# A change to a kernel

A Trainium2 kernel in Tile for eight cores. Each change is traced through the code before it is run; then its result is given, and at the end why.

## The inputs

From the reference program:

~~~python
kernel_name = 'mk_seq_preln_d2_jaxref_r8_156705'
~~~

The reference program's inputs, by name, type and shape, before any split over the cores:

~~~text
L0_attn_x: bfloat16 [2, 512, 512]
L0_attn_Wq: bfloat16 [512, 512]
L0_attn_Wk: bfloat16 [512, 128]
L0_attn_Wv: bfloat16 [512, 128]
L0_attn_Wo: bfloat16 [512, 512]
L0_ffn_w1q: bfloat16 [1376, 128]
L0_ffn_a1: bfloat16 [2, 512]
L0_ffn_b1: bfloat16 [1376, 2]
L0_ffn_w3q: bfloat16 [1376, 128]
L0_ffn_a3: bfloat16 [2, 512]
L0_ffn_b3: bfloat16 [1376, 2]
L0_ffn_w2q: bfloat16 [512, 344]
L0_ffn_a2: bfloat16 [2, 1376]
L0_ffn_b2: bfloat16 [512, 2]
L1_attn_wq: bfloat16 [512, 4096]
L1_attn_wk: bfloat16 [512, 1024]
L1_attn_wv: bfloat16 [512, 1024]
L1_attn_wo: bfloat16 [4096, 512]
L1_ffn_w_gate_up: bfloat16 [2752, 512]
L1_ffn_w_down: bfloat16 [512, 1376]
~~~

## The kernel

This version passes the check below. Parts that the changes do not touch are left out, as marked.

~~~python
import numpy as np
import ml_dtypes
import concourse.bass as bass
from concourse import mybir
A = mybir.AluOpType
AF = mybir.ActivationFunctionType
BF = mybir.dt.bfloat16
F32 = mybir.dt.float32
NPBF = ml_dtypes.bfloat16
ALL8 = ("core_a", "core_b", "hbm")
GROUPS = [list(range(8))]
NEG = -1.0e30
EPS = 1e-5
KO = [0, 512, 896, 1152]
def input_shard_spec():
    return {
        "L0_attn_x": ("core_a", None, None),
        "L1_attn_wq": (None, ALL8),
        "L1_attn_wk": (None, ALL8),
        "L1_attn_wv": (None, ALL8),
        "L1_ffn_w_gate_up": (ALL8, None),
        "L1_ffn_w_down": (ALL8, None),
    }
def _tables():
# ... lines 25 to 29 left out
    HD = 128
# ... lines 31 to 36 left out
    f1 = sc[:, None] * t[None, :]
# ... lines 38 to 58 left out
def kernel(tc, ins, outs):
    nc = tc.nc
    out = outs[0]
    T = _tables()
    d_rope0 = nc.inline_tensor(T["rope0"], name="rope0_tab")
    d_own = nc.inline_tensor(T["own"], name="own_tab")
    d_msk = nc.inline_tensor(T["msk"], name="msk_tab")
# ... lines 66 to 69 left out
    with ExitStack() as es:
        es.enter_context(nc.allow_low_precision(reason="bf16 operands, fp32 accumulation"))
        es.enter_context(nc.allow_non_contiguous_dma(reason="tiny lora factors"))
        P = es.enter_context(tc.sbuf_pool(name="persist", bufs=1))
        W = es.enter_context(tc.sbuf_pool(name="work", bufs=2))
# ... lines 75 to 78 left out
        def pA():
            return psA.tile([128, 512], F32, name="pA")
        def pB():
            return psB.tile([128, 512], F32, name="pB")
        def pC():
            return psC.tile([128, 512], F32, name="pC")
        def pCb():
            return psC.tile([128, 1024], BF, name="pC")
        def pP():
            return psP.tile([128, 512], F32, name="pP")
        def pPb():
            return psP.tile([128, 1024], BF, name="pP")
        pid = nc.partition_id()
        xb = P.tile([128, 4, 512], BF, name="xb", tag="e0")
        xo = P.tile([128, 512], BF, name="xo")
        cst = P.tile([128, 384], BF, name="cst")
        ident, A32, mask1 = cst[:, 0:128], cst[:, 128:256], cst[:, 256:384]
# ... lines 96 to 99 left out
        wkv = P.tile([128, 4, 256], BF, name="wkv")
        nc.sync.dma_start(out=wkv[:, :, 0:128], in_=ins["L0_attn_Wk"].rearrange("(c p) d -> p c d", p=128))
        nc.scalar.dma_start(out=wkv[:, :, 128:256], in_=ins["L0_attn_Wv"].rearrange("(c p) d -> p c d", p=128))
        rope0 = P.tile([128, 4, 32], F32, name="rope0")
        nc.sync.dma_start(out=rope0[:], in_=d_rope0.rearrange("(i p) f -> p i f", p=128))
        wq0 = P.tile([128, 4, 512], BF, name="wq0", tag="e2")
        nc.sync.dma_start(out=wq0[:], in_=ins["L0_attn_Wq"].rearrange("(c p) d -> p c d", p=128))
        ropeo = P.tile([128, 32], F32, name="ropeo")
        nc.gpsimd.dma_start(out=ropeo[:], in_=d_own[bass.ds(pid * 128, 128), :])
        mt0 = P.tile([128, 512], BF, name="mt0")
        maskB = mt0[:, 384:512]
        nc.gpsimd.dma_start(out=maskB, in_=d_msk[bass.ds(pid * 128, 128), :])
        wgu_s = P.tile([128, 3, 512], BF, name="wgu_s", tag="k3")
        wgu = ins["L1_ffn_w_gate_up"]
        nc.sync.dma_start(out=wgu_s[:, 0:2, :], in_=wgu[0:256, :].rearrange("(t p) d -> p t d", p=128))
        nc.sync.dma_start(out=wgu_s[0:88, 2, :], in_=wgu[256:344, :])
        wd_s = P.tile([64, 1376], BF, name="wd_s", tag="k4")
        nc.sync.dma_start(out=wd_s[:], in_=ins["L1_ffn_w_down"][:, :])
        w13 = P.tile([128, 2, 11, 128], BF, name="w13", tag="e5")
        for g, nm in enumerate(("L0_ffn_w1q", "L0_ffn_w3q")):
            nc.sync.dma_start(out=w13[:, g, 0:10, :], in_=ins[nm][0:1280, :].rearrange("(t p) d -> p t d", p=128))
            nc.sync.dma_start(out=w13[0:96, g, 10, :], in_=ins[nm][1280:1376, :])
        w2s = P.tile([128, 4, 344], BF, name="w2s")
# ... lines 123 to 126 left out
        wo0 = P.tile([128, 4, 512], BF, name="wo0", tag="e3")
# ... lines 128 to 130 left out
        a13 = P.tile([4, 512], BF, name="a13")
        for g, (na, nb) in enumerate((("L0_ffn_a1", "L0_ffn_b1"), ("L0_ffn_a3", "L0_ffn_b3"))):
            nc.sync.dma_start(out=a13[2 * g : 2 * g + 2, :], in_=ins[na][:, :])
        a2s = P.tile([2, 1376], BF, name="a2s")
        b2t = P.tile([128, 512], BF, name="b2t")
# ... lines 136 to 138 left out
        wq1 = P.tile([128, 4, 512], BF, name="wq1")
        nc.sync.dma_start(out=wq1[:], in_=ins["L1_attn_wq"].rearrange("(c p) d -> p c d", p=128))
        wkv1 = P.tile([128, 4, 256], BF, name="wkv1")
        nc.sync.dma_start(out=wkv1[:, :, 0:128], in_=ins["L1_attn_wk"].rearrange("(c p) d -> p c d", p=128))
        nc.sync.dma_start(out=wkv1[:, :, 128:256], in_=ins["L1_attn_wv"].rearrange("(c p) d -> p c d", p=128))
        cs1 = P.tile([128, 2, 512], BF, name="cs1")
        nc.sync.dma_start(out=cs1[:], in_=d_cs1.rearrange("p (c t) -> p c t", c=2))
        wo1t = P.tile([128, 32, 512], BF, name="wo1t")
        wov = ins["L1_attn_wo"].rearrange("(h p) n -> p h n", p=128)
        def wo1(hd):
            return wo1t[:, hd, :]
        half = P.tile([128, 4], F32, name="half")
        nc.vector.memset(half[:], -0.5)
        Kp = P.tile([128, 4, 8, 32], BF, name="Kp", tag="k0")
        nc.vector.memset(Kp[:], 0.0)
        nc.vector.memset(Kp[:, :, :, 16:17], -1.0)
        Qp = P.tile([128, 2, 4, 4, 32], BF, name="Qp", tag="k1")
        nc.vector.memset(Qp[:], 0.0)
        mp = P.tile([128, 2, 4, 128], BF, name="mp", tag="k2")
        nc.gpsimd.memset(mp[:], 0.0)
        Va = P.tile([128, 4, 8, 17], BF, name="Va")
        nc.gpsimd.memset(Va[:, :, :, 16:17], 1.0)
        nc.gpsimd.memset(mt0[:, 0:384], 0.0)
        mt1 = P.tile([128, 512], BF, name="mt1")
        Va1 = P.tile([128, 2, 4, 128], BF, name="Va1")
        def layernorm(src, dst):
            st = W.tile([128, 6], F32, name="st", bufs=4)
            mv = W.tile([128, 2], F32, name="mv", bufs=4)
            rs = W.tile([128, 1], F32, name="rs", bufs=4)
            nc.vector.bn_stats(out=st[:], in_=src)
            nc.vector.bn_aggr(out=mv[:], in_=st[:])
            nc.vector.tensor_scalar(rs[:], mv[:, 1:2], EPS, None, op0=A.add)
            nc.gpsimd.tensor_tensor(rs[:], rs[:], half[:, 0:1], op=A.pow)
            nc.vector.tensor_scalar(dst, src, mv[:, 0:1], rs[:], op0=A.subtract, op1=A.mult)
        def transpose4(src, dst, eng):
            pt = pCb()
            for c in range(4):
                nc.tensor.transpose(pt[:, c * 128 : (c + 1) * 128], src[:, c * 128 : (c + 1) * 128], ident)
            pv = pt[:, 0:512].rearrange("p (c t) -> p c t", c=4)
            if eng == "v":
                nc.vector.tensor_copy(dst, pv)
            else:
                nc.scalar.copy(dst, pv)
        def warm(n, lhsT, rhs):
            wf = psP.tile([128, 512], F32, name="pP")
            for _ in range(n):
                nc.tensor.matmul(wf[:], lhsT=lhsT, rhs=rhs, start=True, stop=True)
        zt = P.tile([128, 512], BF, name="zt", tag="e4")
        nc.vector.memset(zt[:], 0.0)
        warm(18, zt[:, 0:128], zt[:])
        xT = P.tile([128, 4, 512], BF, name="xT", tag="e1")
        xoT = P.tile([128, 4, 128], BF, name="xoT")
        KT = [P.tile([128, 512], BF, name=f"KT{g}") for g in range(2)]
        QT = [P.tile([128, 4, 4, 32], BF, name=f"QT{g}") for g in range(2)]
        QTa = [P.tile([128, 4, 4, 32], BF, name=f"QTa{g}") for g in range(2)]
        mv0 = P.tile([128, 4, 2], F32, name="mv0")
        rs0 = P.tile([128, 4], F32, name="rs0")
        for i2 in range(2):
            for i in (2 * i2, 2 * i2 + 1):
                st = W.tile([128, 6], F32, name="st", bufs=4)
# ... lines 199 to 203 left out
        for i2 in range(2):
            kv = pA()
            for ii in range(2):
                i = 2 * i2 + ii
                xn = W.tile([128, 512], BF, name="xn", tag="xn", bufs=5)
                nc.vector.tensor_scalar(xn[:], xb[:, i, :], mv0[:, i, 0:1], rs0[:, i : i + 1], op0=A.subtract, op1=A.mult)
                transpose4(xn, xT[:, :, i * 128 : (i + 1) * 128], "s")
                for c in range(4):
                    nc.tensor.matmul(kv[:, ii * 256 : ii * 256 + 256], lhsT=xT[:, c, i * 128 : (i + 1) * 128], rhs=wkv[:, c, :], start=(c == 0), stop=(c == 3))
            kvv = kv[:].rearrange("p (i v k d) -> p i v k d", i=2, v=2, k=8)
            t1 = W.tile([128, 512], F32, name="rt1", tag="f32", bufs=4)
            t2 = W.tile([128, 512], F32, name="rt2", tag="f32", bufs=4)
# ... lines 216 to 234 left out
        t1 = W.tile([128, 512], F32, name="rt1", tag="f32", bufs=4)
        t2 = W.tile([128, 512], F32, name="rt2", tag="f32", bufs=4)
# ... lines 237 to 240 left out
        for g in range(2):
            qd = Qp[:, g].rearrange("p h s d -> p s h d")
            w1 = t1v[:, 16 * g : 16 * g + 16, :].rearrange("p (s h) d -> p s h d", h=4)
            w2 = t2v[:, 16 * g : 16 * g + 16, :].rearrange("p (s h) d -> p s h d", h=4)
            nc.vector.tensor_tensor(qd[..., 0:8], w1[..., 0:8], w2[..., 8:16], op=A.add)
            nc.vector.tensor_tensor(qd[..., 8:16], w1[..., 8:16], w2[..., 0:8], op=A.add)
        b13 = P.tile([128, 2, 1376], BF, name="b13", tag="e0")
        nc.gpsimd.memset(b13[:], 0.0)
        for g, nb in enumerate(("L0_ffn_b1", "L0_ffn_b3")):
            nc.sync.dma_start(out=b13[2 * g : 2 * g + 2, g, :], in_=ins[nb].rearrange("f c -> c f"))
        u4 = P.tile([128, 128], BF, name="u4")
        u2 = P.tile([128, 128], BF, name="u2")
        nc.gpsimd.memset(u4[:], 0.0)
        nc.gpsimd.memset(u2[:], 0.0)
        nc.gpsimd.memset(mt1[:, 0:384], 0.0)
        nc.gpsimd.tensor_copy(mt1[:, 384:512], mask1)
        for g in range(2):
            pt = pCb()
# ... lines 259 to 262 left out
            for h in range(4):
                nc.tensor.transpose(pq[:, h * 128 : (h + 1) * 128], Qp[:, g, h, :, :], ident)
            nc.vector.tensor_copy(
                QT[g][:].rearrange("p i h r -> p h i r"),
                pq[:, 0:512].rearrange("p (h i r) -> p h i r", h=4, i=4),
            )
        def gather(dst, src, pattern):
            with tc.collective(replica_groups=GROUPS, shared_outs=[dst], sems=1) as cc:
                (recv,) = cc.sems
                n = cc.remote_dma_broadcast_einops(dst, src, remote_sem=recv, repeat=pattern)
                cc.wait_inc(recv, n, acquire=[dst])
        cn = P.tile([128, 4, 8, 16], BF, name="cn")
        for g in range(2):
            for i in range(4):
                N = (i + 1) * 128
                for s in range(4):
                    sp = pA()
                    nc.tensor.matmul(sp[:, 0:N], lhsT=QT[g][32 * s : 32 * s + 32, i, :, :], rhs=KT[g][32 * s : 32 * s + 32, 0:N], start=True, stop=True)
                    scr = W.tile([128, 512], BF, name="scr")
                    nc.vector.tensor_tensor_reduce(
                        out=scr[:, 0:N], in0=sp[:, 0:N], in1=mt0[:, 512 - N : 512], scale=1.0, scalar=-3.0e38,
                        op0=A.add, op1=A.max, accum_out=mp[:, g, i, 32 * s + 16 : 32 * s + 17],
                    )
# ... lines 286 to 291 left out
        pre1 = P.tile([128, 4, 344], BF, name="pre1")
        for c2 in range(2):
            pw = pPb()
            for cc in range(2):
                c = c2 * 2 + cc
                for t, M in enumerate((128, 128, 88)):
                    o = cc * 344 + t * 128
                    nc.tensor.transpose(pw[:, o : o + M], wgu_s[0:M, t, c * 128 : (c + 1) * 128], ident[0:M, 0:M])
            nc.scalar.copy(pre1[:, 2 * c2 : 2 * c2 + 2, :], pw[:, 0:688].rearrange("p (c f) -> p c f", c=2))
        pre1d = P.tile([128, 11, 64], BF, name="pre1d")
        nc.gpsimd.memset(pre1d[:, 10, :], 0.0)
        pw = pPb()
        for it in range(11):
            M = min(128, 1376 - it * 128)
            nc.tensor.transpose(pw[0:M, it * 64 : it * 64 + 64], wd_s[:, it * 128 : it * 128 + M], ident[0:64, 0:64])
        nc.scalar.mul(pre1d[:, 0:10, :], pw[:, 0:640].rearrange("p (c f) -> p c f", f=64), 0.5)
        nc.scalar.mul(pre1d[0:96, 10, :], pw[0:96, 640:704], 0.5)
        Wgu1 = P.tile([128, 4, 2752], BF, name="Wgu1")
        Wd1 = P.tile([128, 11, 512], BF, name="Wd1")
        with tc.collective(replica_groups=GROUPS, shared_outs=[Wgu1[:], Wd1[:]], sems=2) as cc:
            r1, r2 = cc.sems
            n1 = cc.remote_dma_broadcast_einops(Wgu1[:], pre1[:], remote_sem=r1, repeat="R p c f -> S p c (R f)")
            n2 = cc.remote_dma_broadcast_einops(Wd1[:], pre1d[:], remote_sem=r2, repeat="R p c f -> S p c (R f)")
            cc.wait_inc(r1, n1, acquire=[Wgu1[:]])
            cc.wait_inc(r2, n2, acquire=[Wd1[:]])
        w1T = P.tile([128, 2, 1376], BF, name="w1T")
        for g in range(2):
            for lo, hi in ((0, 8), (8, 11)):
                pw = pPb()
                for it in range(lo, hi):
                    M = min(128, 1376 - it * 128)
                    nc.tensor.transpose(pw[:, (it - lo) * 128 : (it - lo) * 128 + M], w13[0:M, g, it, :], ident[0:M, 0:M])
                n = min(hi * 128, 1376) - lo * 128
                nc.scalar.copy(w1T[:, g, lo * 128 : lo * 128 + n], pw[:, 0:n])
        w2T = P.tile([128, 3, 512], BF, name="w2T")
        pw = pPb()
        for t in range(2):
            for k in range(4):
                nc.tensor.transpose(pw[:, t * 512 + k * 128 : t * 512 + k * 128 + 128], w2s[:, k, t * 128 : t * 128 + 128], ident)
        nc.scalar.mul(w2T[:, 0:2, :], pw[:].rearrange("p (t n) -> p t n", t=2), 0.5)
        pw = pPb()
        for k in range(4):
            nc.tensor.transpose(pw[0:88, k * 128 : k * 128 + 128], w2s[:, k, 256:344], ident)
        for c in range(4):
            nc.tensor.transpose(pw[:, 512 + 4 * c : 516 + 4 * c], a13[:, c * 128 : c * 128 + 128], ident[0:4, 0:4])
        for q in range(4):
            for t, M in enumerate((128, 128, 88)):
                o = 528 + (q * 3 + t) * 2
                nc.tensor.transpose(pw[0:M, o : o + 2], a2s[:, q * 344 + t * 128 : q * 344 + t * 128 + M], ident[0:2, 0:2])
        nc.scalar.mul(w2T[0:88, 2, :], pw[0:88, 0:512], 0.5)
        aT = P.tile([128, 4, 4], BF, name="aT")
        nc.vector.tensor_copy(aT[:], pw[:, 512:528].rearrange("p (c f) -> p c f", c=4))
        a2T = P.tile([128, 4, 3, 2], BF, name="a2T")
# ... lines 345 to 349 left out
        for g in range(2):
            PTs = []
            for s in range(4):
                PT = W.tile([128, 1280], BF, name="PT0", tag="PT", bufs=4)
                PTs.append(PT)
            for kt in range(4):
                N = 512 - 128 * kt
# ... lines 357 to 370 left out
            rec = W.tile([128, 4, 4, 1], F32, name="rec0")
# ... lines 372 to 377 left out
        cT = P.tile([128, 4, 4, 32], BF, name="cT")
        nc.vector.tensor_copy(cT[:].rearrange("p h i r -> p i h r"), pt[:, 0:512].rearrange("p (i h r) -> p i h r", i=4, h=4))
        op = pC()
        for h in range(4):
            nc.tensor.matmul(op[:], lhsT=cT[:, h, :, :], rhs=wo0[:, h, :], start=(h == 0), stop=(h == 3))
        warm(7, wo0[:, 0, 0:128], cT[:])
        x1 = P.tile([128, 512], F32, name="x1")
        nc.vector.tensor_tensor(x1[:], op[:], xo[:], op=A.add)
        def ffn(xin, xout, Wg, Wu, Wd, tag):
            xn = W.tile([128, 512], BF, name="xn", tag="xn", bufs=5)
            layernorm(xin, xn[:])
            xnT = W.tile([128, 4, 128], BF, name="fxT")
            transpose4(xn, xnT[:], "v")
            hT = P.tile([128, 11, 128], BF, name="hT", tag="k4")
            for b0 in range(0, 11, 4):
                tiles = list(range(b0, min(b0 + 4, 11)))
                gp, up = pA(), pB()
                for it in tiles:
                    M = min(128, 1376 - it * 128)
                    o = (it - b0) * 128
                    for (ps, Wm) in ((gp, Wg), (up, Wu)):
                        for c in range(4):
                            nc.tensor.matmul(ps[0:M, o : o + 128], lhsT=Wm[:, c, it * 128 : it * 128 + M], rhs=xnT[:, c, :], start=(c == 0), stop=(c == 3))
                full = [it for it in tiles if it < 10]
                parts = [(128, 0, len(full) * 128, b0)]
                if 10 in tiles:
                    parts.append((96, len(full) * 128, len(full) * 128 + 128, 10))
                for (M, lo, hi, it0) in parts:
                    th = W.tile([128, 512], F32, name="th", tag="f32", bufs=4)
                    nc.scalar.activation(th[0:M, lo:hi], gp[0:M, lo:hi], AF.Tanh, scale=0.5)
                    tg = W.tile([128, 512], F32, name="tg", tag="f32", bufs=4)
                    nc.vector.scalar_tensor_tensor(tg[0:M, lo:hi], th[0:M, lo:hi], 1.0, gp[0:M, lo:hi], op0=A.add, op1=A.mult)
                    hv = hT[0:M, it0 : it0 + (hi - lo) // 128, :].rearrange("p a t -> p (a t)")
                    nc.vector.tensor_tensor(hv, tg[0:M, lo:hi], up[0:M, lo:hi], op=A.mult)
            yp = pC()
            for it in range(11):
                M = min(128, 1376 - it * 128)
                nc.tensor.matmul(yp[:], lhsT=hT[0:M, it, :], rhs=Wd[0:M, it, :], start=(it == 0), stop=(it == 10))
            nc.vector.tensor_tensor(xout, yp[:], xin, op=A.add)
        x2 = P.tile([128, 512], F32, name="x2", tag="k2")
        xn = W.tile([128, 512], BF, name="xn", tag="xn", bufs=5)
        layernorm(x1[:], xn[:])
# ... lines 420 to 422 left out
        xnT = W.tile([128, 4, 128], BF, name="fxT")
# ... lines 424 to 427 left out
        xsT = P.tile([128, 128], BF, name="xsT")
        nc.scalar.copy(xsT[:], px[:, 0:128])
        pu = pC()
        for c in range(4):
            nc.tensor.matmul(pu[0:4, 0:128], lhsT=aT[:, c, :], rhs=xnT[:, c, :], start=(c == 0), stop=(c == 3))
        nc.scalar.mul(u4[0:4, :], pu[0:4, 0:128], 0.5)
        h0 = P.tile([128, 3, 4, 128], BF, name="h0", tag="k3")
        hs = P.tile([128, 3, 128], BF, name="hs")
        for t, M in enumerate((128, 128, 88)):
            gp, up = pA(), pB()
            for q in range(4):
                o = q * 344 + t * 128
                for g, ps in ((0, gp), (1, up)):
                    nc.tensor.matmul(ps[0:M, q * 128 : q * 128 + 128], lhsT=w1T[:, g, o : o + M], rhs=xsT[:], start=True, stop=False)
                    nc.tensor.matmul(ps[0:M, q * 128 : q * 128 + 128], lhsT=b13[:, g, o : o + M], rhs=u4[:], start=False, stop=True)
            th = W.tile([128, 512], F32, name="th", tag="f32", bufs=4)
            nc.scalar.activation(th[0:M, :], gp[0:M, :], AF.Tanh, scale=0.5)
            tg = W.tile([128, 512], F32, name="tg", tag="f32", bufs=4)
            nc.vector.scalar_tensor_tensor(tg[0:M, :], th[0:M, :], 1.0, gp[0:M, :], op0=A.add, op1=A.mult)
            nc.vector.tensor_tensor(h0[0:M, t].rearrange("p q n -> p (q n)"), tg[0:M, :], up[0:M, :], op=A.mult)
            ht = W.tile([128, 2, 128], BF, name="ht")
            nc.vector.tensor_tensor(ht[0:M], h0[0:M, t, 0:2, :], h0[0:M, t, 2:4, :], op=A.add)
            nc.vector.tensor_tensor(hs[0:M, t, :], ht[0:M, 0, :], ht[0:M, 1, :], op=A.add)
        pu = pC()
        for t, M in enumerate((128, 128, 88)):
            for q in range(4):
                nc.tensor.matmul(pu[0:2, 0:128], lhsT=a2T[0:M, q, t, :], rhs=h0[0:M, t, q, :], start=(t == 0 and q == 0), stop=(t == 2 and q == 3))
        nc.scalar.mul(u2[0:2, :], pu[0:2, 0:128], 0.25)
        yp = pC()
        for t, M in enumerate((128, 128, 88)):
            nc.tensor.matmul(yp[:], lhsT=hs[0:M, t, :], rhs=w2T[0:M, t, :], start=(t == 0), stop=False)
        nc.tensor.matmul(yp[:], lhsT=u2[:], rhs=b2t[:], start=False, stop=True)
        nc.vector.tensor_tensor(x2[:], yp[:], x1[:], op=A.add)
        xn = W.tile([128, 512], BF, name="xn", tag="xn", bufs=5)
        layernorm(x2[:], xn[:])
        xs = P.tile([128, 4, 128], BF, name="xs")
        transpose4(xn, xs[:], "v")
        xg = P.tile([128, 16, 8, 32], BF, name="xg", tag="xgfin")
        xsv = xs[:].rearrange("p c (i r) -> p (c i) r", r=32)
        with tc.collective(replica_groups=GROUPS, shared_outs=[xg[:]], sems=1) as cc:
            n = cc.remote_dma_broadcast_einops(xg[:, 0:8], xsv[:, 0:8], remote_sem=cc.sems[0], repeat="R p f r -> S p f R r")
            n += cc.remote_dma_broadcast_einops(xg[:, 8:16], xsv[:, 8:16], remote_sem=cc.sems[0], repeat="R p f r -> S p f R r")
            cc.wait_inc(cc.sems[0], n, acquire=[xg[:]])
        KT1 = P.tile([128, 2, 512], BF, name="KT1", tag="k0")
        QT1t = [P.tile([128, 2, 2, 512], BF, name=f"QT1_{q}", tag=f"e{1 + q}") for q in range(2)]
        QT1 = [QT1t[h // 2][:, h % 2] for h in range(4)]
        def xview(b, c):
            return xg[:, 4 * c : 4 * c + 4, 4 * b : 4 * b + 4, :]
        def proj_rope(wsl, b, dst):
            ps = pA()
            for c in range(4):
                nc.tensor.matmul(ps[:], lhsT=wsl(c), rhs=xview(b, c), start=(c == 0), stop=(c == 3))
            qb = W.tile([128, 512], BF, name="qb", tag="qb", bufs=3)
            nc.scalar.copy(qb[:], ps[:])
            t1 = W.tile([128, 512], BF, name="qt1", bufs=3)
            t2 = W.tile([128, 512], BF, name="qt2", bufs=3)
            nc.gpsimd.tensor_tensor(t1[:], qb[:], cs1[:, 0, :], op=A.mult)
            nc.vector.tensor_tensor(t2[0:64, :], qb[64:128, :], cs1[64:128, 1, :], op=A.mult)
            nc.vector.tensor_tensor(t2[64:128, :], qb[0:64, :], cs1[0:64, 1, :], op=A.mult)
            nc.vector.tensor_tensor(dst, t1[:], t2[:], op=A.add)
        sendt = [P.tile([128, 2, 8, 128], BF, name="send01", tag="e0"), P.tile([128, 2, 8, 128], BF, name="send23", tag="e4")]
        recvt = [P.tile([128, 2, 8, 128], BF, name="recv01", tag="e3"), P.tile([128, 2, 8, 128], BF, name="recv23", tag="e5")]
        send = [sendt[h // 2][:, h % 2] for h in range(4)]
        recv = [recvt[h // 2][:, h % 2] for h in range(4)]
# ... lines 492 to 499 left out
        wop = pP()
        def wo_part(h):
            for c in range(8):
                nc.tensor.matmul(wop[:], lhsT=recv[h][:, c, :], rhs=wo1(4 * c + h), start=(h == 0 and c == 0), stop=(h == 3 and c == 7))
        with tc.collective(replica_groups=GROUPS, shared_outs=recv, sems=4) as cc:
            for h in range(4):
                for b in range(2):
                    proj_rope(lambda c: wq1[:, c, h * 128 : (h + 1) * 128], b, QT1[h][:, b, :])
            for h in range(4):
                for b in range(2):
                    nm = W.tile([128, 4], F32, name="nm", bufs=3)
                    ls = W.tile([128, 4], F32, name="ls", bufs=3)
                    PT = W.tile([128, 4, 512], BF, name="PT1", tag="PT", bufs=4)
                    for qt in range(4):
                        N = (qt + 1) * 128
                        sp = pA()
                        nc.tensor.matmul(sp[:, 0:N], lhsT=QT1[h][:, b, qt * 128 : (qt + 1) * 128], rhs=KT1[:, b, 0:N], start=True, stop=True)
                        sm = W.tile([128, 512], F32, name="sm", tag="f32", bufs=4)
# ... lines 518 to 521 left out
                        pe = W.tile([128, 512], BF, name="pe", tag="xn", bufs=5)
                        nc.scalar.activation(pe[:, 0:N], sm[:, 0:N], AF.Exp, scale=-1.0, bias=nm[:, qt : qt + 1], accum_out=ls[:, qt : qt + 1])
                        pt = psB.tile([128, 1024], BF, name="pB")
# ... lines 525 to 532 left out
                    rc = W.tile([128, 4], BF, name="rc")
# ... lines 534 to 537 left out
                    rbs = W.tile([128, 512], BF, name="rbs", tag="qb", bufs=3)
# ... lines 539 to 548 left out
                n = cc.remote_dma_broadcast_einops(recv[h], send[h], remote_sem=cc.sems[h], rearrange="R p S f -> S p R f")
                cc.wait_inc(cc.sems[h], n, acquire=[recv[h]])
                if h > 0:
                    wo_part(h - 1)
        wo_part(3)
        op = wop
        x3 = P.tile([128, 512], F32, name="x3", tag="k1")
        nc.vector.tensor_tensor(x3[:], op[:], x2[:], op=A.add)
        xf = P.tile([128, 512], BF, name="xf")
        ffn(x3[:], xf[:], Wgu1[:, :, 0:1376], Wgu1[:, :, 1376:2752], Wd1, "f1")
        fin = P.tile([128, 8, 512], BF, name="fin", tag="xgfin")
        gather(fin[:], xf[:], "R p f -> S p R f")
        outv = out[:, :, :].rearrange("b (i j r) d -> i r b j d", i=4, j=4)
        for i in range(4):
            for b in range(2):
                nc.sync.dma_start(out=outv[i, :, b], in_=fin[32 * i : 32 * i + 32, 4 * b : 4 * b + 4, :])
~~~

## The check

Each version is built for the chip and then run in the instruction-level simulator with its race detector on. The run must end, and the outputs must be finite and agree with the reference within bounds. A version can fail by a data race, a semaphore race, a deadlock, NaN or inf, wrong values, a read of memory that it has not written, or a refusal by the build. The simulator fills memory that was never written with NaN and refuses most reads of bytes that still belong to an earlier tile. Tile gives a tile its slot at its first write; tiles of one tag take their slots in the order in which the code first writes them, while other ready work may be reordered; a deadlock over slots is found when the kernel is built.

## Change 1, to the kernel above

~~~diff
--- before.py
+++ after.py
@@ -105,10 +105,24 @@
         wq0 = P.tile([128, 4, 512], BF, name="wq0", tag="e2")
         nc.sync.dma_start(out=wq0[:], in_=ins["L0_attn_Wq"].rearrange("(c p) d -> p c d", p=128))
         ropeo = P.tile([128, 32], F32, name="ropeo")
-        nc.gpsimd.dma_start(out=ropeo[:], in_=d_own[bass.ds(pid * 128, 128), :])
         mt0 = P.tile([128, 512], BF, name="mt0")
         maskB = mt0[:, 384:512]
-        nc.gpsimd.dma_start(out=maskB, in_=d_msk[bass.ds(pid * 128, 128), :])
+        half = P.tile([128, 4], F32, name="half")
+        mp = P.tile([128, 2, 4, 128], BF, name="mp", tag="k2")
+        Va = P.tile([128, 4, 8, 17], BF, name="Va")
+        mt1 = P.tile([128, 512], BF, name="mt1")
+        u4 = P.tile([128, 128], BF, name="u4")
+        u2 = P.tile([128, 128], BF, name="u2")
+        with tc.manual_schedule(engines={nc.gpsimd.engine}):
+            nc.gpsimd.memset(half[:], -0.5)
+            nc.gpsimd.memset(mp[:], 0.0)
+            nc.gpsimd.memset(Va[:, :, :, 16:17], 1.0)
+            nc.gpsimd.memset(mt0[:, 0:384], 0.0)
+            nc.gpsimd.memset(u4[:], 0.0)
+            nc.gpsimd.memset(u2[:], 0.0)
+            nc.gpsimd.memset(mt1[:, 0:384], 0.0)
+            nc.gpsimd.dma_start(out=ropeo[:], in_=d_own[bass.ds(pid * 128, 128), :])
+            nc.gpsimd.dma_start(out=maskB, in_=d_msk[bass.ds(pid * 128, 128), :])
         wgu_s = P.tile([128, 3, 512], BF, name="wgu_s", tag="k3")
         wgu = ins["L1_ffn_w_gate_up"]
         nc.sync.dma_start(out=wgu_s[:, 0:2, :], in_=wgu[0:256, :].rearrange("(t p) d -> p t d", p=128))
@@ -147,19 +161,13 @@
         wov = ins["L1_attn_wo"].rearrange("(h p) n -> p h n", p=128)
         def wo1(hd):
             return wo1t[:, hd, :]
-        half = P.tile([128, 4], F32, name="half")
-        nc.vector.memset(half[:], -0.5)
+        zt = P.tile([128, 512], BF, name="zt", tag="e4")
+        nc.vector.memset(zt[:], 0.0)
         Kp = P.tile([128, 4, 8, 32], BF, name="Kp", tag="k0")
         nc.vector.memset(Kp[:], 0.0)
         nc.vector.memset(Kp[:, :, :, 16:17], -1.0)
         Qp = P.tile([128, 2, 4, 4, 32], BF, name="Qp", tag="k1")
         nc.vector.memset(Qp[:], 0.0)
-        mp = P.tile([128, 2, 4, 128], BF, name="mp", tag="k2")
-        nc.gpsimd.memset(mp[:], 0.0)
-        Va = P.tile([128, 4, 8, 17], BF, name="Va")
-        nc.gpsimd.memset(Va[:, :, :, 16:17], 1.0)
-        nc.gpsimd.memset(mt0[:, 0:384], 0.0)
-        mt1 = P.tile([128, 512], BF, name="mt1")
         Va1 = P.tile([128, 2, 4, 128], BF, name="Va1")
         def layernorm(src, dst):
             st = W.tile([128, 6], F32, name="st", bufs=4)
@@ -183,8 +191,6 @@
             wf = psP.tile([128, 512], F32, name="pP")
             for _ in range(n):
                 nc.tensor.matmul(wf[:], lhsT=lhsT, rhs=rhs, start=True, stop=True)
-        zt = P.tile([128, 512], BF, name="zt", tag="e4")
-        nc.vector.memset(zt[:], 0.0)
         warm(18, zt[:, 0:128], zt[:])
         xT = P.tile([128, 4, 512], BF, name="xT", tag="e1")
         xoT = P.tile([128, 4, 128], BF, name="xoT")
@@ -207,7 +213,7 @@
                 i = 2 * i2 + ii
                 xn = W.tile([128, 512], BF, name="xn", tag="xn", bufs=5)
                 nc.vector.tensor_scalar(xn[:], xb[:, i, :], mv0[:, i, 0:1], rs0[:, i : i + 1], op0=A.subtract, op1=A.mult)
-                transpose4(xn, xT[:, :, i * 128 : (i + 1) * 128], "s")
+                transpose4(xn, xT[:, :, i * 128 : (i + 1) * 128], "s" if ii == 0 else "v")
                 for c in range(4):
                     nc.tensor.matmul(kv[:, ii * 256 : ii * 256 + 256], lhsT=xT[:, c, i * 128 : (i + 1) * 128], rhs=wkv[:, c, :], start=(c == 0), stop=(c == 3))
             kvv = kv[:].rearrange("p (i v k d) -> p i v k d", i=2, v=2, k=8)
@@ -242,17 +248,13 @@
             qd = Qp[:, g].rearrange("p h s d -> p s h d")
             w1 = t1v[:, 16 * g : 16 * g + 16, :].rearrange("p (s h) d -> p s h d", h=4)
             w2 = t2v[:, 16 * g : 16 * g + 16, :].rearrange("p (s h) d -> p s h d", h=4)
-            nc.vector.tensor_tensor(qd[..., 0:8], w1[..., 0:8], w2[..., 8:16], op=A.add)
-            nc.vector.tensor_tensor(qd[..., 8:16], w1[..., 8:16], w2[..., 0:8], op=A.add)
+            eng = nc.vector if g == 0 else nc.gpsimd
+            eng.tensor_tensor(qd[..., 0:8], w1[..., 0:8], w2[..., 8:16], op=A.add)
+            eng.tensor_tensor(qd[..., 8:16], w1[..., 8:16], w2[..., 0:8], op=A.add)
         b13 = P.tile([128, 2, 1376], BF, name="b13", tag="e0")
         nc.gpsimd.memset(b13[:], 0.0)
         for g, nb in enumerate(("L0_ffn_b1", "L0_ffn_b3")):
             nc.sync.dma_start(out=b13[2 * g : 2 * g + 2, g, :], in_=ins[nb].rearrange("f c -> c f"))
-        u4 = P.tile([128, 128], BF, name="u4")
-        u2 = P.tile([128, 128], BF, name="u2")
-        nc.gpsimd.memset(u4[:], 0.0)
-        nc.gpsimd.memset(u2[:], 0.0)
-        nc.gpsimd.memset(mt1[:, 0:384], 0.0)
         nc.gpsimd.tensor_copy(mt1[:, 384:512], mask1)
         for g in range(2):
             pt = pCb()
@@ -262,10 +264,13 @@
             pq = pCb()
             for h in range(4):
                 nc.tensor.transpose(pq[:, h * 128 : (h + 1) * 128], Qp[:, g, h, :, :], ident)
-            nc.vector.tensor_copy(
+            qt_ev = nc.vector.tensor_copy(
                 QT[g][:].rearrange("p i h r -> p h i r"),
                 pq[:, 0:512].rearrange("p (h i r) -> p h i r", h=4, i=4),
             )
+        ident2 = P.tile([128, 128], BF, name="ident2")
+        gate = nc.gpsimd.tensor_copy(ident2[:], ident)
+        tc.add_manual_dep(gate.ins, qt_ev.ins.name, mybir.DependencyInfo(mybir.DependencyClass.Sync, mybir.DependencyReason.DATA), reason="start the weight preparation behind the first layer's q and k")
         def gather(dst, src, pattern):
             with tc.collective(replica_groups=GROUPS, shared_outs=[dst], sems=1) as cc:
                 (recv,) = cc.sems
@@ -276,9 +281,9 @@
             for i in range(4):
                 N = (i + 1) * 128
                 for s in range(4):
-                    sp = pA()
+                    sp = pB() if g == 0 and s % 2 else pA()
                     nc.tensor.matmul(sp[:, 0:N], lhsT=QT[g][32 * s : 32 * s + 32, i, :, :], rhs=KT[g][32 * s : 32 * s + 32, 0:N], start=True, stop=True)
-                    scr = W.tile([128, 512], BF, name="scr")
+                    scr = W.tile([128, 512], BF, name="scr", tag="qb", bufs=3)
                     nc.vector.tensor_tensor_reduce(
                         out=scr[:, 0:N], in0=sp[:, 0:N], in1=mt0[:, 512 - N : 512], scale=1.0, scalar=-3.0e38,
                         op0=A.add, op1=A.max, accum_out=mp[:, g, i, 32 * s + 16 : 32 * s + 17],
@@ -296,23 +301,25 @@
                 c = c2 * 2 + cc
                 for t, M in enumerate((128, 128, 88)):
                     o = cc * 344 + t * 128
-                    nc.tensor.transpose(pw[:, o : o + M], wgu_s[0:M, t, c * 128 : (c + 1) * 128], ident[0:M, 0:M])
+                    nc.tensor.transpose(pw[:, o : o + M], wgu_s[0:M, t, c * 128 : (c + 1) * 128], ident2[0:M, 0:M])
             nc.scalar.copy(pre1[:, 2 * c2 : 2 * c2 + 2, :], pw[:, 0:688].rearrange("p (c f) -> p c f", c=2))
         pre1d = P.tile([128, 11, 64], BF, name="pre1d")
         nc.gpsimd.memset(pre1d[:, 10, :], 0.0)
         pw = pPb()
         for it in range(11):
             M = min(128, 1376 - it * 128)
-            nc.tensor.transpose(pw[0:M, it * 64 : it * 64 + 64], wd_s[:, it * 128 : it * 128 + M], ident[0:64, 0:64])
+            nc.tensor.transpose(pw[0:M, it * 64 : it * 64 + 64], wd_s[:, it * 128 : it * 128 + M], ident2[0:64, 0:64])
         nc.scalar.mul(pre1d[:, 0:10, :], pw[:, 0:640].rearrange("p (c f) -> p c f", f=64), 0.5)
         nc.scalar.mul(pre1d[0:96, 10, :], pw[0:96, 640:704], 0.5)
-        Wgu1 = P.tile([128, 4, 2752], BF, name="Wgu1")
+        Wgu1t = P.tile([128, 4, 2784], BF, name="Wgu1")
+        Wgu1 = Wgu1t
+        nc.gpsimd.memset(Wgu1t[:, :, 2752:2784], 0.0)
         Wd1 = P.tile([128, 11, 512], BF, name="Wd1")
-        with tc.collective(replica_groups=GROUPS, shared_outs=[Wgu1[:], Wd1[:]], sems=2) as cc:
+        with tc.collective(replica_groups=GROUPS, shared_outs=[Wgu1[:, :, 0:2752], Wd1[:]], sems=2) as cc:
             r1, r2 = cc.sems
-            n1 = cc.remote_dma_broadcast_einops(Wgu1[:], pre1[:], remote_sem=r1, repeat="R p c f -> S p c (R f)")
+            n1 = cc.remote_dma_broadcast_einops(Wgu1[:, :, 0:2752], pre1[:], remote_sem=r1, repeat="R p c f -> S p c (R f)")
             n2 = cc.remote_dma_broadcast_einops(Wd1[:], pre1d[:], remote_sem=r2, repeat="R p c f -> S p c (R f)")
-            cc.wait_inc(r1, n1, acquire=[Wgu1[:]])
+            cc.wait_inc(r1, n1, acquire=[Wgu1[:, :, 0:2752]])
             cc.wait_inc(r2, n2, acquire=[Wd1[:]])
         w1T = P.tile([128, 2, 1376], BF, name="w1T")
         for g in range(2):
@@ -320,24 +327,24 @@
                 pw = pPb()
                 for it in range(lo, hi):
                     M = min(128, 1376 - it * 128)
-                    nc.tensor.transpose(pw[:, (it - lo) * 128 : (it - lo) * 128 + M], w13[0:M, g, it, :], ident[0:M, 0:M])
+                    nc.tensor.transpose(pw[:, (it - lo) * 128 : (it - lo) * 128 + M], w13[0:M, g, it, :], ident2[0:M, 0:M])
                 n = min(hi * 128, 1376) - lo * 128
                 nc.scalar.copy(w1T[:, g, lo * 128 : lo * 128 + n], pw[:, 0:n])
         w2T = P.tile([128, 3, 512], BF, name="w2T")
         pw = pPb()
         for t in range(2):
             for k in range(4):
-                nc.tensor.transpose(pw[:, t * 512 + k * 128 : t * 512 + k * 128 + 128], w2s[:, k, t * 128 : t * 128 + 128], ident)
+                nc.tensor.transpose(pw[:, t * 512 + k * 128 : t * 512 + k * 128 + 128], w2s[:, k, t * 128 : t * 128 + 128], ident2)
         nc.scalar.mul(w2T[:, 0:2, :], pw[:].rearrange("p (t n) -> p t n", t=2), 0.5)
         pw = pPb()
         for k in range(4):
-            nc.tensor.transpose(pw[0:88, k * 128 : k * 128 + 128], w2s[:, k, 256:344], ident)
+            nc.tensor.transpose(pw[0:88, k * 128 : k * 128 + 128], w2s[:, k, 256:344], ident2)
         for c in range(4):
-            nc.tensor.transpose(pw[:, 512 + 4 * c : 516 + 4 * c], a13[:, c * 128 : c * 128 + 128], ident[0:4, 0:4])
+            nc.tensor.transpose(pw[:, 512 + 4 * c : 516 + 4 * c], a13[:, c * 128 : c * 128 + 128], ident2[0:4, 0:4])
         for q in range(4):
             for t, M in enumerate((128, 128, 88)):
                 o = 528 + (q * 3 + t) * 2
-                nc.tensor.transpose(pw[0:M, o : o + 2], a2s[:, q * 344 + t * 128 : q * 344 + t * 128 + M], ident[0:2, 0:2])
+                nc.tensor.transpose(pw[0:M, o : o + 2], a2s[:, q * 344 + t * 128 : q * 344 + t * 128 + M], ident2[0:2, 0:2])
         nc.scalar.mul(w2T[0:88, 2, :], pw[0:88, 0:512], 0.5)
         aT = P.tile([128, 4, 4], BF, name="aT")
         nc.vector.tensor_copy(aT[:], pw[:, 512:528].rearrange("p (c f) -> p c f", c=4))
@@ -378,45 +385,27 @@
         cT = P.tile([128, 4, 4, 32], BF, name="cT")
         nc.vector.tensor_copy(cT[:].rearrange("p h i r -> p i h r"), pt[:, 0:512].rearrange("p (i h r) -> p i h r", i=4, h=4))
         op = pC()
+        nc.tensor.matmul(op[:], lhsT=ident, rhs=xo[:], start=True, stop=False)
         for h in range(4):
-            nc.tensor.matmul(op[:], lhsT=cT[:, h, :, :], rhs=wo0[:, h, :], start=(h == 0), stop=(h == 3))
+            nc.tensor.matmul(op[:], lhsT=cT[:, h, :, :], rhs=wo0[:, h, :], start=False, stop=(h == 3))
         warm(7, wo0[:, 0, 0:128], cT[:])
-        x1 = P.tile([128, 512], F32, name="x1")
-        nc.vector.tensor_tensor(x1[:], op[:], xo[:], op=A.add)
-        def ffn(xin, xout, Wg, Wu, Wd, tag):
+        def norm_and_split(ps, nm, tag):
+            xs_ = W.tile([128, 512], F32, name="xf32", tag="f32", bufs=4)
+            nc.scalar.copy(xs_[:], ps[:])
+            st = W.tile([128, 6], F32, name="st", bufs=4)
+            mv = W.tile([128, 2], F32, name="mv", bufs=4)
+            rs = W.tile([128, 1], F32, name="rs", bufs=4)
+            nc.vector.bn_stats(out=st[:], in_=ps[:])
+            nc.vector.bn_aggr(out=mv[:], in_=st[:])
+            nc.vector.tensor_scalar(rs[:], mv[:, 1:2], EPS, None, op0=A.add)
+            nc.gpsimd.tensor_tensor(rs[:], rs[:], half[:, 0:1], op=A.pow)
             xn = W.tile([128, 512], BF, name="xn", tag="xn", bufs=5)
-            layernorm(xin, xn[:])
-            xnT = W.tile([128, 4, 128], BF, name="fxT")
-            transpose4(xn, xnT[:], "v")
-            hT = P.tile([128, 11, 128], BF, name="hT", tag="k4")
-            for b0 in range(0, 11, 4):
-                tiles = list(range(b0, min(b0 + 4, 11)))
-                gp, up = pA(), pB()
-                for it in tiles:
-                    M = min(128, 1376 - it * 128)
-                    o = (it - b0) * 128
-                    for (ps, Wm) in ((gp, Wg), (up, Wu)):
-                        for c in range(4):
-                            nc.tensor.matmul(ps[0:M, o : o + 128], lhsT=Wm[:, c, it * 128 : it * 128 + M], rhs=xnT[:, c, :], start=(c == 0), stop=(c == 3))
-                full = [it for it in tiles if it < 10]
-                parts = [(128, 0, len(full) * 128, b0)]
-                if 10 in tiles:
-                    parts.append((96, len(full) * 128, len(full) * 128 + 128, 10))
-                for (M, lo, hi, it0) in parts:
-                    th = W.tile([128, 512], F32, name="th", tag="f32", bufs=4)
-                    nc.scalar.activation(th[0:M, lo:hi], gp[0:M, lo:hi], AF.Tanh, scale=0.5)
-                    tg = W.tile([128, 512], F32, name="tg", tag="f32", bufs=4)
-                    nc.vector.scalar_tensor_tensor(tg[0:M, lo:hi], th[0:M, lo:hi], 1.0, gp[0:M, lo:hi], op0=A.add, op1=A.mult)
-                    hv = hT[0:M, it0 : it0 + (hi - lo) // 128, :].rearrange("p a t -> p (a t)")
-                    nc.vector.tensor_tensor(hv, tg[0:M, lo:hi], up[0:M, lo:hi], op=A.mult)
-            yp = pC()
-            for it in range(11):
-                M = min(128, 1376 - it * 128)
-                nc.tensor.matmul(yp[:], lhsT=hT[0:M, it, :], rhs=Wd[0:M, it, :], start=(it == 0), stop=(it == 10))
-            nc.vector.tensor_tensor(xout, yp[:], xin, op=A.add)
-        x2 = P.tile([128, 512], F32, name="x2", tag="k2")
-        xn = W.tile([128, 512], BF, name="xn", tag="xn", bufs=5)
-        layernorm(x1[:], xn[:])
+            nc.vector.tensor_scalar(xn[:], xs_[:], mv[:, 0:1], rs[:], op0=A.subtract, op1=A.mult)
+            hl = P.tile([128, 2, 512], BF, name=nm, tag=tag)
+            nc.gpsimd.tensor_copy(hl[:, 0, :], xs_[:])
+            nc.gpsimd.tensor_tensor(hl[:, 1, :], xs_[:], hl[:, 0, :], op=A.subtract)
+            return xn, hl
+        xn, hl1 = norm_and_split(op, "hl1", "hla")
         pt = pCb()
         for c in range(4):
             nc.tensor.transpose(pt[:, c * 128 : (c + 1) * 128], xn[:, c * 128 : (c + 1) * 128], ident)
@@ -431,20 +420,27 @@
         for c in range(4):
             nc.tensor.matmul(pu[0:4, 0:128], lhsT=aT[:, c, :], rhs=xnT[:, c, :], start=(c == 0), stop=(c == 3))
         nc.scalar.mul(u4[0:4, :], pu[0:4, 0:128], 0.5)
+        yp = pP()
+        nc.tensor.matmul(yp[:], lhsT=ident, rhs=hl1[:, 0, :], start=True, stop=False)
+        nc.tensor.matmul(yp[:], lhsT=ident, rhs=hl1[:, 1, :], start=False, stop=False)
         h0 = P.tile([128, 3, 4, 128], BF, name="h0", tag="k3")
         hs = P.tile([128, 3, 128], BF, name="hs")
+        def swiglu(gp, up, dst, M, n):
+            th = W.tile([128, 512], BF, name="th", tag="qb", bufs=3)
+            nc.scalar.activation(th[0:M, 0:n], gp[0:M, 0:n], AF.Tanh, scale=0.5)
+            ub = W.tile([128, 512], BF, name="ub", tag="qt1", bufs=3)
+            nc.scalar.copy(ub[0:M, 0:n], up[0:M, 0:n])
+            tg = W.tile([128, 512], BF, name="tg", tag="qt2", bufs=3)
+            nc.vector.scalar_tensor_tensor(tg[0:M, 0:n], th[0:M, 0:n], 1.0, gp[0:M, 0:n], op0=A.add, op1=A.mult)
+            nc.vector.tensor_tensor(dst, tg[0:M, 0:n], ub[0:M, 0:n], op=A.mult)
         for t, M in enumerate((128, 128, 88)):
             gp, up = pA(), pB()
-            for q in range(4):
-                o = q * 344 + t * 128
-                for g, ps in ((0, gp), (1, up)):
+            for g, ps in ((0, gp), (1, up)):
+                for q in range(4):
+                    o = q * 344 + t * 128
                     nc.tensor.matmul(ps[0:M, q * 128 : q * 128 + 128], lhsT=w1T[:, g, o : o + M], rhs=xsT[:], start=True, stop=False)
                     nc.tensor.matmul(ps[0:M, q * 128 : q * 128 + 128], lhsT=b13[:, g, o : o + M], rhs=u4[:], start=False, stop=True)
-            th = W.tile([128, 512], F32, name="th", tag="f32", bufs=4)
-            nc.scalar.activation(th[0:M, :], gp[0:M, :], AF.Tanh, scale=0.5)
-            tg = W.tile([128, 512], F32, name="tg", tag="f32", bufs=4)
-            nc.vector.scalar_tensor_tensor(tg[0:M, :], th[0:M, :], 1.0, gp[0:M, :], op0=A.add, op1=A.mult)
-            nc.vector.tensor_tensor(h0[0:M, t].rearrange("p q n -> p (q n)"), tg[0:M, :], up[0:M, :], op=A.mult)
+            swiglu(gp, up, h0[0:M, t].rearrange("p q n -> p (q n)"), M, 512)
             ht = W.tile([128, 2, 128], BF, name="ht")
             nc.vector.tensor_tensor(ht[0:M], h0[0:M, t, 0:2, :], h0[0:M, t, 2:4, :], op=A.add)
             nc.vector.tensor_tensor(hs[0:M, t, :], ht[0:M, 0, :], ht[0:M, 1, :], op=A.add)
@@ -453,13 +449,10 @@
             for q in range(4):
                 nc.tensor.matmul(pu[0:2, 0:128], lhsT=a2T[0:M, q, t, :], rhs=h0[0:M, t, q, :], start=(t == 0 and q == 0), stop=(t == 2 and q == 3))
         nc.scalar.mul(u2[0:2, :], pu[0:2, 0:128], 0.25)
-        yp = pC()
         for t, M in enumerate((128, 128, 88)):
-            nc.tensor.matmul(yp[:], lhsT=hs[0:M, t, :], rhs=w2T[0:M, t, :], start=(t == 0), stop=False)
+            nc.tensor.matmul(yp[:], lhsT=hs[0:M, t, :], rhs=w2T[0:M, t, :], start=False, stop=False)
         nc.tensor.matmul(yp[:], lhsT=u2[:], rhs=b2t[:], start=False, stop=True)
-        nc.vector.tensor_tensor(x2[:], yp[:], x1[:], op=A.add)
-        xn = W.tile([128, 512], BF, name="xn", tag="xn", bufs=5)
-        layernorm(x2[:], xn[:])
+        xn, hl2 = norm_and_split(yp, "hl2", "hlb")
         xs = P.tile([128, 4, 128], BF, name="xs")
         transpose4(xn, xs[:], "v")
         xg = P.tile([128, 16, 8, 32], BF, name="xg", tag="xgfin")
@@ -468,6 +461,9 @@
             n = cc.remote_dma_broadcast_einops(xg[:, 0:8], xsv[:, 0:8], remote_sem=cc.sems[0], repeat="R p f r -> S p f R r")
             n += cc.remote_dma_broadcast_einops(xg[:, 8:16], xsv[:, 8:16], remote_sem=cc.sems[0], repeat="R p f r -> S p f R r")
             cc.wait_inc(cc.sems[0], n, acquire=[xg[:]])
+        wf = pC()
+        for _ in range(38):
+            nc.tensor.matmul(wf[:, 0:256], lhsT=wo0[:, 0, 0:128], rhs=hs[:, 0:2, :], start=True, stop=True)
         KT1 = P.tile([128, 2, 512], BF, name="KT1", tag="k0")
         QT1t = [P.tile([128, 2, 2, 512], BF, name=f"QT1_{q}", tag=f"e{1 + q}") for q in range(2)]
         QT1 = [QT1t[h // 2][:, h % 2] for h in range(4)]
@@ -484,7 +480,7 @@
             nc.gpsimd.tensor_tensor(t1[:], qb[:], cs1[:, 0, :], op=A.mult)
             nc.vector.tensor_tensor(t2[0:64, :], qb[64:128, :], cs1[64:128, 1, :], op=A.mult)
             nc.vector.tensor_tensor(t2[64:128, :], qb[0:64, :], cs1[0:64, 1, :], op=A.mult)
-            nc.vector.tensor_tensor(dst, t1[:], t2[:], op=A.add)
+            nc.gpsimd.tensor_tensor(dst, t1[:], t2[:], op=A.add)
         sendt = [P.tile([128, 2, 8, 128], BF, name="send01", tag="e0"), P.tile([128, 2, 8, 128], BF, name="send23", tag="e4")]
         recvt = [P.tile([128, 2, 8, 128], BF, name="recv01", tag="e3"), P.tile([128, 2, 8, 128], BF, name="recv23", tag="e5")]
         send = [sendt[h // 2][:, h % 2] for h in range(4)]
@@ -499,13 +495,19 @@
             nc.scalar.copy(Va1[:, b], vp[:].rearrange("p (i d) -> p i d", i=4))
         wop = pP()
         def wo_part(h):
+            if h == 0:
+                nc.tensor.matmul(wop[:], lhsT=ident, rhs=hl2[:, 0, :], start=True, stop=False)
+                nc.tensor.matmul(wop[:], lhsT=ident, rhs=hl2[:, 1, :], start=False, stop=False)
             for c in range(8):
-                nc.tensor.matmul(wop[:], lhsT=recv[h][:, c, :], rhs=wo1(4 * c + h), start=(h == 0 and c == 0), stop=(h == 3 and c == 7))
+                nc.tensor.matmul(wop[:], lhsT=recv[h][:, c, :], rhs=wo1(4 * c + h), start=False, stop=(h == 3 and c == 7))
+        def q_proj(h):
+            for b in range(2):
+                proj_rope(lambda c: wq1[:, c, h * 128 : (h + 1) * 128], b, QT1[h][:, b, :])
         with tc.collective(replica_groups=GROUPS, shared_outs=recv, sems=4) as cc:
+            q_proj(0)
             for h in range(4):
-                for b in range(2):
-                    proj_rope(lambda c: wq1[:, c, h * 128 : (h + 1) * 128], b, QT1[h][:, b, :])
-            for h in range(4):
+                if h < 3:
+                    q_proj(h + 1)
                 for b in range(2):
                     nm = W.tile([128, 4], F32, name="nm", bufs=3)
                     ls = W.tile([128, 4], F32, name="ls", bufs=3)
@@ -551,14 +553,42 @@
                 if h > 0:
                     wo_part(h - 1)
         wo_part(3)
-        op = wop
-        x3 = P.tile([128, 512], F32, name="x3", tag="k1")
-        nc.vector.tensor_tensor(x3[:], op[:], x2[:], op=A.add)
-        xf = P.tile([128, 512], BF, name="xf")
-        ffn(x3[:], xf[:], Wgu1[:, :, 0:1376], Wgu1[:, :, 1376:2752], Wd1, "f1")
-        fin = P.tile([128, 8, 512], BF, name="fin", tag="xgfin")
-        gather(fin[:], xf[:], "R p f -> S p R f")
+        wf = pC()
+        for _ in range(20):
+            nc.tensor.matmul(wf[:], lhsT=ident, rhs=send[3][:, 4:8, :], start=True, stop=True)
+        xn, hl3 = norm_and_split(wop, "hl3", "hla")
+        xnT = W.tile([128, 4, 128], BF, name="fxT")
+        transpose4(xn, xnT[:], "v")
+        yps = [pP(), pC()]
+        hT = P.tile([128, 11, 128], BF, name="hT", tag="k4")
+        for b0, nt in ((0, 4), (4, 4), (8, 3)):
+            gp, up = pA(), pB()
+            for (ps, g) in ((gp, 0), (up, 1)):
+                for k in range(nt):
+                    o = g * 1376 + (b0 + k) * 128
+                    for c in range(4):
+                        nc.tensor.matmul(ps[:, k * 128 : k * 128 + 128], lhsT=Wgu1[:, c, o : o + 128], rhs=xnT[:, c, :], start=(c == 0), stop=(c == 3))
+            swiglu(gp, up, hT[:, b0 : b0 + nt, :].rearrange("p a t -> p (a t)"), 128, nt * 128)
+        fint = P.tile([128, 2, 8, 256], BF, name="fin", tag="xgfin")
+        fin = [fint[:, i] for i in range(2)]
+        xf = [P.tile([128, 256], BF, name=f"xf{i}") for i in range(2)]
         outv = out[:, :, :].rearrange("b (i j r) d -> i r b j d", i=4, j=4)
-        for i in range(4):
-            for b in range(2):
-                nc.sync.dma_start(out=outv[i, :, b], in_=fin[32 * i : 32 * i + 32, 4 * b : 4 * b + 4, :])
+        with tc.collective(replica_groups=GROUPS, shared_outs=fin, sems=2) as cc:
+            for i in range(2):
+                yp = yps[i]
+                sl = slice(256 * i, 256 * i + 256)
+                nc.tensor.matmul(yp[:, 0:256], lhsT=ident, rhs=hl3[:, 0, sl], start=True, stop=False)
+                nc.tensor.matmul(yp[:, 0:256], lhsT=ident, rhs=hl3[:, 1, sl], start=False, stop=False)
+                for it in range(11):
+                    M = min(128, 1376 - it * 128)
+                    nc.tensor.matmul(yp[:, 0:256], lhsT=hT[0:M, it, :], rhs=Wd1[0:M, it, sl], start=False, stop=(it == 10))
+                nc.vector.tensor_copy(xf[i][:], yp[:, 0:256])
+                n = cc.remote_dma_broadcast_einops(fin[i], xf[i][:], remote_sem=cc.sems[i], repeat="R p f -> S p R f")
+                cc.wait_inc(cc.sems[i], n, acquire=[fin[i]])
+        k = 0
+        for i in range(2):
+            for q in range(4):
+                for b in range(2):
+                    eng = (nc.sync, nc.scalar)[k % 2]
+                    k += 1
+                    eng.dma_start(out=outv[q, :, b, :, 256 * i : 256 * i + 256], in_=fin[i][32 * q : 32 * q + 32, 4 * b : 4 * b + 4, :])
~~~

### Trace

1. The diff's hunks, in order.
 - GpSimd start-up: `half`, `mp` (k2), `Va`, `mt1`, `u4`, `u2` move up; seven memsets and two DMAs go under `tc.manual_schedule`.
 - `zt` (e4) moves up; the second transpose of each pair leaves PSUM on VectorE.
 - `Qp` for g=1 is written by GpSimd.
 - `ident2` and a manual dependency; the weight transposes read `ident2`.
 - Score tiles alternate pA/pB for g=0; `scr` joins tag qb.
 - `Wgu1` grows from 2752 to 2784 columns, with the tail zeroed.
 - Residuals x1, x2, x3 become hi/lo bf16 pairs (hla, hlb) added by identity matmuls.
 - `swiglu` uses bf16 temporaries in qb, qt1, qt2.
 - `yp` moves to pP; 38 and 20 dummy matmuls are added on pC.
 - `proj_rope`'s last add goes to GpSimd; q projections are staggered by one head.
 - The last FFN uses full 128-row tiles; the final gather and the output split in two.

2. Start-up block. Each early name is written before any reader: `half` feeds the later `pow`, `mt0[:, 0:384]` and `maskB = mt0[:, 384:512]` are disjoint, and `u4`/`u2` get their small rows from ScalarE much later. Could moving the `mp` memset upset tag k2? `x2` no longer uses k2, so `mp` is its only printed occupant. `zt` is zeroed before `warm(18, zt[:, 0:128], zt[:])`, and send23 takes e4 long after. This closes.

3. GpSimd operands. Are any in PSUM? `w1`, `w2` derive from `rt1`/`rt2`, W-pool fp32 tiles; `Qp` is SBUF. `t1`, `t2` and `dst` (QT1/KT1) in `proj_rope` are SBUF bf16. In `norm_and_split`, ScalarE first makes `xs_`, and GpSimd reads only `rs`, `half`, `xs_` and `hl`. `hl[:, 1]` depends on `hl[:, 0]` from the previous Pool instruction, the case of the Trainium skill's page "GPSIMD Engine Reference": consecutive Pool instructions are no barrier between cores. Here each core reads its own partitions, and the tile dependency is tracked as well.

4. Manual dependency. Is there a cycle? `gate` copies `ident` into `ident2` and is tied to `qt_ev`, the g=1 QT copy. `qt_ev` needs the transposes of `Qp[:, 1]`, hence the GpSimd adds traced before `gate`. None of these reads `ident2`. Taken in the opposite sense, `qt_ev` would wait for a copy needing only `ident`. Neither direction closes a cycle; `ident2` has one writer before all its transposes.

5. Score tiles. For g=0, s=0..3 go pA, pB, pA, pB, each with its own `sp`. Four row tiles (32·s) may run together, and the PSUM page warns that different row tiles must not write one bank at once. Each `sp` is a separate tile, and reuse of a slot follows the VectorE `tensor_tensor_reduce` that read it. `scr` is 1024 bytes, the same as `qb`, with no later reader.

6. `Wgu1` tail. For it=10, g=1: o = 1376 + 1280 = 2656, so the slice is 2656:2784, exactly the new width. Columns 2752:2784 are zeroed by GpSimd; 0:2752 arrive from peers as 8·344. The two regions do not overlap, so order between them is immaterial. For it=10, g=0: 1280:1408 takes 32 up-projection columns; finite garbage reaches `hT` rows 96..127 of tile 10. Does anything consume them? `M = min(128, 1376 - 1280) = 96`, and both `hT[0:M, it, :]` and `Wd1[0:M, it, sl]` stop at 96. Not read.

7. Accumulation groups. `op`: identity·xo with start, then four heads with start=False, stop at h=3. `yp`: hl1 hi with start, lo, three `hs` matmuls, then `u2`, stop. It stays open while gp (pA), up (pB) and `pu` (pC) run. As the PSUM page says, a start clears written-bits across its whole 2 KiB bank; does any such start hit `yp`'s bank? The others are separate live tiles, so separate banks. Within gp, q=0 completes its pair before q=1 starts, and completed columns are not added to again. `wop`: the starting matmul is in `wo_part(0)`, and c=0 no longer starts. The final groups are one start, one lo, eleven products, stop at it=10.

8. PSUM slots. The pool lines are left out, so take one slot per pool as the worst case. pP: the weight-preparation `pw` tiles and warm's `wf` end, then `yp` opens; `norm_and_split(yp, ...)` reads it before `wop`'s first write; `wop` is read by the third `norm_and_split` before `yps[0]` is written. pC: `wf` of 20 matmuls, `pt` of `transpose4`, then `yps[1]`. No tile needs its successor. ScalarE's copy and VectorE's `bn_stats` share one bank, which would collide unsynchronised, but Tile serialises two engines on a bank.

9. Dummy operands. The 38 matmuls read `hs[:, 0:2, :]`: t=0 and t=1 have M=128, so all rows are written; t=2, with 88 rows, is not touched. `wo0` (e3) is still live, since `recvt` comes later and its slot must await these readers. The 20 matmuls read `send[3][:, 4:8, :]`, 512 columns, after its broadcast was traced. The lines filling `send` are left out; the whole of it is broadcast.

10. W and P tags. `norm_and_split` holds one of four f32 slots. hl1 (hla) is finished when `yp` is, before hl3. `swiglu` holds one tile in each of qb, qt1, qt2; ub's last reader is the multiply in the same call. Staggering: `q_proj(0)`, then h=0 runs `q_proj(1)`, up to h=2 running `q_proj(3)`; each QT1[h] precedes its scores, and `h` is a parameter, so the lambda captures correctly. SBUF grows by about 256 + 4096 + 256 and loses x1 (2048) and scr (2·1024), a net of about 0.5 KiB; the total cannot be formed.

11. Final gather. `fint` is 2·8·256·2 = 8192 bytes, equal to `xg`, in xgfin; every `xg` reader precedes it. Each half has its own semaphore and region. i=0 sends `xf[0]` and waits sems[0]; i=1 uses sems[1]. Does i=0's wait block a peer? Every core issues its half 0 without needing a peer's half 1, so no. Output for q=3, b=1, i=1: `outv[3, :, 1, :, 256:512]` is [32, 4, 256], and `fin[1][96:128, 4:8, :]` is the same. All 16 pieces cover the output.

12. Values. hi+lo keeps about 16 bits of the residual. `Wd1` and `w2T` keep the 0.5 factor for (1+tanh)·g·up. A bf16 `th` near -1 adds roughly 2^-9·|g|, comparable with the bf16 operands elsewhere. Do left-out lines still read the deleted `x1` or `x2`? They are not printed, so nothing rests on that.

13. The steps yield no failure. The riskiest new access is the widened `Wgu1` read with its garbage rows, closed by the memset of 2752:2784 and by `hT[0:M, it, :]`. Residual doubt lies in the builder's treatment of the manual schedule, the Sync dependency and the strided shared output. The forecast is that the version passes.

Verdict before the run: it passes the check (chance of passing: 77 in 100).

### Result

The version passed the check.

## Why change 1 passed

A near version read memory that it had not written, or went out of bounds:

~~~text
concourse.bass_interp.WorkerFailure: Worker process crashed during simulation: 1 (exit code 1), 2 (exit code 1), 3 (exit code 1), 4 (exit code 1), 5 (exit code 1), 6 (exit code 1), 8 (exit code 1)
Worker 1 raised RuntimeError: Attempt to read data for sbuf tensor hs_908 (id: 123) accessed memory that's partially uninitialized
(The other workers' errors are in this exception's `raised`, and on stderr.)
~~~

From that version to this one:

~~~diff
--- before.py
+++ after.py
@@ -463,6 +463,6 @@
             cc.wait_inc(cc.sems[0], n, acquire=[xg[:]])
         wf = pC()
-        for _ in range(26):
-            nc.tensor.matmul(wf[:, 0:384], lhsT=wo0[:, 0, 0:128], rhs=hs[:], start=True, stop=True)
+        for _ in range(38):
+            nc.tensor.matmul(wf[:, 0:256], lhsT=wo0[:, 0, 0:128], rhs=hs[:, 0:2, :], start=True, stop=True)
         KT1 = P.tile([128, 2, 512], BF, name="KT1", tag="k0")
         QT1t = [P.tile([128, 2, 2, 512], BF, name=f"QT1_{q}", tag=f"e{1 + q}") for q in range(2)]
~~~

The place that could break most easily is the added dummy loop on `wf`. `hs` is `P.tile([128, 3, 128], BF, name="hs")`, and its only writer is `nc.vector.tensor_tensor(hs[0:M, t, :], ...)` with M = 128, 128, 88. Rows 88 to 127 of `hs[:, 2, :]`, 40 partitions by 128 columns, are therefore never written.

The near version passed `rhs=hs[:]`, all 384 columns on all 128 partitions. Worker 1 refused it: "sbuf tensor hs_908 ... accessed memory that's partially uninitialized". The message names the tensor, not the instruction, but only this loop differs. `rhs=hs[:, 0:2, :]` reads 256 columns, all written at t = 0 and t = 1. The real consumer was always safe, because it slices `lhsT=hs[0:M, t, :]`.

The deciding rule is the checker's, stated under "The check" and shown by the message: a matmul's read of never-written bytes fails even when nothing uses the result, as with `wf`.

The widened `Wgu1` is held by the same rule. Its slice 2656:2784 reaches 32 columns that no peer sends, and `nc.gpsimd.memset(Wgu1t[:, :, 2752:2784], 0.0)` writes them. A version without that memset was not run.

On a chip. No chip run of this version is shown, and a pass in the simulator leaves that open.

The trace in hindsight. The forecast was right. Step 9 decided it: "t=2, with 88 rows, is not touched" is exactly what separates this version from the near one. Step 13 ranked the `Wgu1` tail as riskiest instead, though that was closed correctly in step 6.

Two statements are false. Step 6 says that "finite garbage reaches `hT` rows 96..127 of tile 10", and step 13 repeats "garbage rows": only the gate rows in `gp` hold garbage. The same rows of `up` come from the zeroed columns 2752:2784, so the multiply in `swiglu` writes zeros to `hT`. The conclusion of step 6 stands, since those rows are not read. Step 11: "i=0 sends `xf[0]` and waits sems[0]"; `cc.wait_inc` by default executes nothing and holds no engine, and later reads and writes of `fin[0]` wait for the count.

Step 9 (the filling of `send[3]`) rested partly on left-out lines, step 12 left open whether such lines read the deleted `x1` or `x2`, and step 8 assumed slot counts. The pass settles step 13's doubts about the manual schedule, the Sync dependency and the strided shared output, for build and simulator only.

To carry over. When dummy matmuls are added to keep TensorE busy, compare their operand slices with the rows each loop trip really wrote, the short last tile above all; an unused result does not excuse an unwritten operand in this check.
